# A change to a kernel

A Trainium2 kernel in raw Bass. Each change is traced through the code before it is run; then its result is given, and at the end why.

## The inputs

From the reference program:

~~~python
kernel_name = 'mk_hybrid_d1_jaxref_r8_6e7c26'
~~~

The reference program's inputs, by name, type and shape:

~~~text
L0_attn_a_x: float32 [32, 256, 128]
L0_attn_a_Wq: float32 [128, 128]
L0_attn_a_bq: float32 [128]
L0_attn_a_Wk: float32 [128, 128]
L0_attn_a_bk: float32 [128]
L0_attn_a_Wv: float32 [128, 128]
L0_attn_a_bv: float32 [128]
L0_attn_a_Wo: float32 [128, 128]
L0_attn_a_bo: float32 [128]
L0_attn_b_w_q: float32 [128, 128]
L0_attn_b_s_q: float32 []
L0_attn_b_b_q: float32 [128]
L0_attn_b_w_k: float32 [128, 128]
L0_attn_b_s_k: float32 []
L0_attn_b_b_k: float32 [128]
L0_attn_b_w_v: float32 [128, 128]
L0_attn_b_s_v: float32 []
L0_attn_b_b_v: float32 [128]
L0_attn_b_w_o: float32 [128, 128]
L0_attn_b_s_o: float32 []
L0_attn_b_b_o: float32 [128]
L0_ffn_W: float32 [128, 128]
L0_ffn_b: float32 [128]
L0_ffn_lora_down: float32 [4, 100]
L0_ffn_lora_up: float32 [50, 4]
L0_ffn_down_aux: float32 [100, 128]
L0_ffn_up_aux: float32 [128, 50]
~~~

## The kernel

This version passes the check below.

~~~python
import concourse.bass as bass
from concourse import mybir
from contextlib import ExitStack
TURNS, HALF = 64, 32
T, C, H, D = 256, 128, 16, 8
TT = T // 128
TERMS = [(0, 0), (0, 1), (0, 2), (1, 0), (1, 1), (2, 0)]
TERM_RUNS = [(0, 3), (1, 2), (2, 1)]
KMAX = 72
KALL = 74
SLOTS = H // 2
LN_EPS = 1e-5
FIRST, LAST = -5, TURNS + 3
UNROLL = 4
SEGMENTS = [(FIRST, 12, False), (7, 20, True), (27, 12, False), (39, 20, True), (59, 9, False)]
assert SEGMENTS[-1][0] + SEGMENTS[-1][1] - 1 == LAST
ST_BANK = [0, 1, 2] * 5 + [1]
ST_BEFORE = [max(j for j in range(-H, h) if ST_BANK[j % H] == ST_BANK[h]) for h in range(H)]
class Step:
    def __init__(self, c, i=None):
        self.c, self.i = c, i
    def has(self, off):
        return 0 <= self.c + off < TURNS
    def second(self, off):
        return self.c + off >= HALF
    def ring(self, off, size):
        return (self.c + off) % size
    def lin(self, per, off, extra=0):
        base = per * (self.c + off) + extra
        return base if self.i is None else self.i * (UNROLL * per) + base
def reach(eng, sem, n, per, off, extra=0):
    if per * (n.c + off) + extra > 0:
        eng.wait_ge(sem, n.lin(per, off, extra))
def reach_all(eng, n, *targets):
    values = [(sem, n.lin(per, off, extra)) for sem, per, off, extra in targets if per * (n.c + off) + extra > 0]
    if n.i is not None:
        values = [(sem, eng.to_reg(value)) for sem, value in values]
    for sem, value in values:
        eng.wait_ge(sem, value)
def steps(eng, body):
    for first, count, looped in SEGMENTS:
        if looped:
            with eng.Fori(0, count // UNROLL) as i:
                for u in range(UNROLL):
                    body(Step(first + u, i))
        else:
            for c in range(first, first + count):
                body(Step(c))
PACKS = {
    "pack_first": [("ident", 128, 128), ("wqT0", 128, 128), ("wkT0", 128, 128), ("cols0", 128, 3), ("cols1", 128, 3),
                   ("lo_downT", 100, 4), ("aux_down", 100, 128), ("lo_upT", 4, 50), ("aux_upT", 50, 128),
                   ("wfT", 128, 128)],
    "pack_second": [("cos_t", 128, 512), ("sin_t", 128, 512), ("wqT1", 128, 128), ("wkT1", 128, 128)]
                   + [(f"{w}{a}{r}", 128, 128) for a in range(2)
                      for w, r in (("wvT", ""), ("woT", ""), ("woP", 0), ("woP", 1))],
    "pack_rows": [("bo0", 128, 128), ("bo1", 128, 128), ("bf", 128, 128), ("scal", 128, 4)],
}
def build(nc, io, out):
    F32, BF16 = mybir.dt.float32, mybir.dt.bfloat16
    ALU, ACT, AX = mybir.AluOpType, mybir.ActivationFunctionType, mybir.AxisListType.X
    ctx = ExitStack()
    with ctx:
        def sb(name, shape, dt=F32):
            return ctx.enter_context(nc.sbuf_tensor(name, shape, dt))
        def sem(name):
            return ctx.enter_context(nc.semaphore(name))
        mid = nc.dram_tensor("mid", [HALF, T, C], F32, kind="Internal").ap()
        parts_dram = nc.dram_tensor("parts_dram", [2, 3, 2, 128, T], BF16, kind="Internal").ap()
        rsum_dram = nc.dram_tensor("rsum_dram", [128, 32], F32, kind="Internal").ap()
        packed = {}
        for name, fields in PACKS.items():
            tile = sb(name, [128, sum(width for _, _, width in fields)])
            at = 0
            for field, rows, width in fields:
                packed[field] = tile[0:rows, at:at + width]
                at += width
            packed[name] = tile[:, :]
        ident, wfT = packed["ident"], packed["wfT"]
        cos_t, sin_t = (packed[f].rearrange("p (w t) -> p w t", w=2) for f in ("cos_t", "sin_t"))
        wqT, wkT, wvT, woT, cols, bo_rows = ([packed[f"{f}{a}"] for a in range(2)]
                                             for f in ("wqT", "wkT", "wvT", "woT", "cols", "bo"))
        woP = [[packed[f"woP{a}{r}"] for r in range(2)] for a in range(2)]
        bf_rows, scal = packed["bf"], packed["scal"]
        lo_downT, aux_down, lo_upT, aux_upT = (packed[f] for f in ("lo_downT", "aux_down", "lo_upT", "aux_upT"))
        bv_rep = sb("bv_rep", [128, 2, 128])
        lo1 = sb("lo1", [4, 128])
        lo2 = sb("lo2", [50, 128])
        half_neg = sb("half_neg", [128, TT])
        xa = sb("xa", [128, 2, 2, TT, C])
        xr = sb("xr", [128, 2, 2, TT, C])
        x2 = sb("x2", [128, 2, 2, TT, C])
        xn = sb("xn", [128, TT, C])
        xnT = sb("xnT", [128, 4, T])
        qk_raw = sb("qk_raw", [128, 2, T])
        qk_swap = sb("qk_swap", [128, 2, T])
        qk_cos = sb("qk_cos", [128, 2, T])
        qk = sb("qk", [128, 2, 2, T])
        rest = sb("rest", [128, 2, T])
        part = sb("part", [128, 3, 2, T], BF16)
        qs = sb("qs", [KALL + 22, 4, H, T], BF16)
        ks = sb("ks", [KALL + 22, 4, H, T], BF16)
        mx = sb("mx", [128, 2, TT, H])
        mrow = sb("mrow", [H, 2, 2, T], BF16)
        vpad = sb("vpad", [128, 2, TT, 2, 8, 32])
        pt = sb("pt", [128, 4, 4, TT, T])
        o_sb = sb("o_sb", [128, 2, 2, T])
        rs = sb("rs", [128, 32])
        rinv = sb("rinv", [128, 32])
        rb = sb("rb", [128, 2, T])
        ctxn = sb("ctxn", [128, 2, T])
        xb = sb("xb", [128, TT, C])
        x1 = sb("x1", [128, TT, C])
        x1b = sb("x1b", [128, TT, C])
        x1n = sb("x1n", [128, TT, C])
        x1nT = sb("x1nT", [128, T])
        st1 = sb("st1", [128, TT, 6])
        mv1 = sb("mv1", [128, TT, 2])
        ve1 = sb("ve1", [128, TT])
        rstd1 = sb("rstd1", [128, TT])
        st2 = sb("st2", [128, TT, 6])
        mv2 = sb("mv2", [128, TT, 2])
        ve2 = sb("ve2", [128, TT])
        rstd2 = sb("rstd2", [128, TT])
        ps_st = ctx.enter_context(nc.psum_tensor("ps_st", [128, 3, TT, T], F32))
        ps_mx = ctx.enter_context(nc.psum_tensor("ps_mx", [128, 2, TT, T], F32))
        ps_pv = ctx.enter_context(nc.psum_tensor("ps_pv", [128, 2, T], F32))
        ps_small = ctx.enter_context(nc.psum_tensor("ps_small", [128, 2, 512], F32))
        consts_in, fill_in = sem("consts_in"), sem("fill_in")
        setup_pe, setup_dve, setup_pool = sem("setup_pe"), sem("setup_dve"), sem("setup_pool")
        xa_in = sem("xa_in")
        xr_in = sem("xr_in")
        x2_out = sem("x2_out")
        parts_out = sem("parts_out")
        stacks_in = sem("stacks_in")
        mrows_in = sem("mrows_in")
        rsum_in = sem("rsum_in")
        rinv_out = sem("rinv_out")
        rb_in = sem("rb_in")
        aggr1, aggr2 = sem("aggr1"), sem("aggr2")
        stats1, ve1_ok, rstd1_ok, xn_ok = sem("stats1"), sem("ve1_ok"), sem("rstd1_ok"), sem("xn_ok")
        xnT_ps, xnT_ok = sem("xnT_ps"), sem("xnT_ok")
        qk_ps, qk_ok, rope_a, rope_ok = sem("qk_ps"), sem("qk_ok"), sem("rope_a"), sem("rope_ok")
        part1_ok, part2_ok, rest_ok, parts_ok = sem("part1_ok"), sem("part2_ok"), sem("rest_ok"), sem("parts_ok")
        v_ps, v_ok = sem("v_ps"), sem("v_ok")
        mx_ps = sem("mx_ps")
        mx_ok = sem("mx_ok")
        mrow_ps, mrow1_ok, mrow2_ok = sem("mrow_ps"), sem("mrow1_ok"), sem("mrow2_ok")
        st_ps = sem("st_ps")
        exp_ok = sem("exp_ok")
        pv_ps = sem("pv_ps")
        o_ok, rinv_ok, norm_ok = sem("o_ok"), sem("rinv_ok"), sem("norm_ok")
        y_ps, xb_ok, x1_ok, x1b_ok = sem("y_ps"), sem("xb_ok"), sem("x1_ok"), sem("x1b_ok")
        stats2, ve2_ok, rstd2_ok, x1n_ok = sem("stats2"), sem("ve2_ok"), sem("rstd2_ok"), sem("x1n_ok")
        x1nT_ps, x1nT_ok = sem("x1nT_ps"), sem("x1nT_ok")
        z_ps, x2_ok = sem("z_ps"), sem("x2_ok")
        SMALL = {"xnT": (4, xnT_ok), "mrow": (1, mrow2_ok), "qk": (4, qk_ok), "x1nT": (-3, x1nT_ok),
                 "y": (-2, x1_ok), "v": (1, v_ok), "z": (-3, x2_ok)}
        ORDER = list(SMALL)
        def small(n, name, later=0):
            return ps_small[:, (n.c - later + ORDER.index(name)) % 2]
        def small_bank_free(eng, n, name):
            for at in range(ORDER.index(name) - 2, -3 * len(ORDER), -2):
                off, reader = SMALL[ORDER[at % len(ORDER)]]
                off += at // len(ORDER)
                if n.has(off):
                    return reach(eng, reader, n, 1, off + 1)
        block = ctx.enter_context(nc.Block())
        N_CONST = 16 * len(PACKS)
        N_FIXED = 10
        def pair_of(tensor, n, off):
            view = tensor.rearrange("(g two) (i p) c -> p g two i c", two=2, p=128)
            base = (n.c + off) // 2 % (HALF // 2)
            if n.i is None:
                return view[:, base]
            return view[:, bass.ds(n.i * (UNROLL // 2) + base, 1)].rearrange("p g two i c -> p (g two) i c")
        @block.sync
        def _(sp):
            sp.dma_start(xa[:, 0], pair_of(io["x"], Step(FIRST), -FIRST)).then_inc(xa_in, 16)
            sp.dma_start(packed["pack_first"], io["pack_first"]).then_inc(consts_in, 16)
            sp.dma_start(packed["pack_rows"], io["pack_rows"].partition_broadcast(128)).then_inc(consts_in, 16)
            rows = KALL - 48
            for stack, value in ((qs, 0), (ks, 1)):
                sp.dma_start(stack[48:KALL], io["fill"][value].partition_broadcast(rows)
                             .unsqueeze(1).broadcast_to((rows, 4, H * T))).then_inc(fill_in, 16)
            sp.dma_start(packed["pack_second"], io["pack_second"]).then_inc(consts_in, 16)
            def load_x(n, off, to, done):
                sp.dma_start(to[:, (n.c + off) // 2 % 2], pair_of(mid if n.second(off) else io["x"], n, off)
                             ).then_inc(done, 16)
            def step(n):
                load_xa, load_xr = n.c % 2 and n.has(5) and n.c > FIRST, n.c % 2 and n.has(-1)
                store = n.c % 2 and n.has(-4)
                waits = []
                if n.has(1):
                    waits += [(mrows_in, 32, 1, 0), (mrow1_ok, 1, 2, 0), (mrow2_ok, 1, 2, 0)]
                if load_xa:
                    waits += [(xa_in, 8, 5, 0), (xn_ok, 1, 3, 0)]
                    if n.second(5):
                        waits += [(x2_out, 8, 7 - HALF, 0)]
                if load_xr:
                    waits += [(xr_in, 8, -1, 0), (xb_ok, 1, -3, 0)]
                reach_all(sp, n, *waits)
                if n.has(1):
                    for i in range(2):
                        sp.dma_start(qs[KMAX + i:KMAX + i + 1, n.ring(1, 4)], mrow[:, n.ring(1, 2), i]
                                     ).then_inc(mrows_in, 16)
                if load_xa:
                    load_x(n, 5, xa, xa_in)
                if load_xr:
                    load_x(n, -1, xr, xr_in)
                waits = []
                if n.has(-1):
                    waits += [(rsum_in, 32, -1, 0), (o_ok, 1, 0, 0), (rinv_ok, 1, -1, 0)]
                if store:
                    waits += [(x2_out, 8, -5, 0), (x2_ok, 1, -3, 0)]
                reach_all(sp, n, *waits)
                if n.has(-1):
                    for i in range(2):
                        sp.dma_start(rs[64 * i:64 * i + 64, :], o_sb[16 + i:128:32, n.ring(-1, 2)]
                                     ).then_inc(rsum_in, 16)
                if store:
                    sp.dma_start(pair_of(out if n.second(-4) else mid, n, -5), x2[:, (n.c - 5) // 2 % 2]
                                 ).then_inc(x2_out, 16)
                if n.has(3):
                    reach_all(sp, n, (parts_ok, 1, 4, 0), (stacks_in, 96, 3, 0))
                    sp.dma_start(parts_dram[n.ring(3, 2)].rearrange("s w p t -> p (s w) t"),
                                 part[:, :, :, :].rearrange("p s w t -> p (s w) t")).then_inc(parts_out, 16)
                    reach_all(sp, n,
                              (parts_out, 16, 4, 0),
                              (st_ps, 16, 0, 0))
                    src = parts_dram[n.ring(3, 2)].rearrange("s w (d h) t -> s w d (h t)", d=D)
                    row = 0
                    for a, many in TERM_RUNS:
                        q_src = src[a:a + 1, 0].broadcast_to((many, D, H * T))
                        sp.dma_start(qs[row:row + many * D, n.ring(3, 4)], q_src).then_inc(stacks_in, 16)
                        sp.dma_start(ks[row:row + many * D, n.ring(3, 4)], src[0:many, 1]).then_inc(stacks_in, 16)
                        row += many * D
                if n.has(-1):
                    reach_all(sp, n, (rinv_ok, 1, 0, 0), (rb_in, 32, -1, 0))
                    sp.dma_start(rsum_dram, rinv[:, :]).then_inc(rinv_out, 16)
                    reach_all(sp, n, (rinv_out, 16, 0, 0), (norm_ok, 1, -1, 0))
                    back = rsum_dram.rearrange("(i j c) n -> i j (c n)", i=2, j=4)
                    for i in range(2):
                        sp.dma_start(rb[i:128:2], back[i].unsqueeze(1).broadcast_to((4, 16, 512))
                                     ).then_inc(rb_in, 16)
            steps(sp, step)
            sp.wait_ge(x2_out, 8 * TURNS)
        @block.gpsimd
        def _(pool):
            fixed = [(half_neg[:, :], -0.5), (vpad[:, :, :, :, :, :], 0.0)]
            fixed += [(vpad[:, ring, s, i, :, 16 + i:32:2], 1.0)
                      for i in range(2) for ring in range(2) for s in range(TT)]
            assert len(fixed) == N_FIXED
            for done, (place, value) in enumerate(fixed):
                nc.gpsimd.memset(place, value).then_inc(setup_pool, 1)
                pool.wait_ge(setup_pool, done + 1)
            pool.wait_ge(setup_dve, 5)
            def step(n):
                if n.has(-3):
                    reach(pool, ve2_ok, n, 1, -2)
                    nc.gpsimd.tensor_tensor(rstd2[:, :], ve2[:, :], half_neg[:, :], ALU.pow).then_inc(rstd2_ok, 1)
                if n.has(3):
                    now = qk[:, n.ring(3, 2)]
                    reach(pool, part1_ok, n, 1, 4)
                    nc.gpsimd.tensor_tensor(part[:, 1], now, part[:, 0], ALU.subtract)
                    nc.gpsimd.tensor_tensor(rest[:, :, :], now, part[:, 0], ALU.subtract).then_inc(rest_ok, 1)
                    reach(pool, rest_ok, n, 1, 4)
                    nc.gpsimd.tensor_tensor(part[:, 2], rest[:, :, :], part[:, 1], ALU.subtract).then_inc(parts_ok, 1)
                if n.has(-2):
                    reach(pool, rb_in, n, 32, -1)
                    reach(pool, y_ps, n, 1, -2)
                    nc.gpsimd.tensor_tensor(ctxn[:, :, :], o_sb[:, n.ring(-2, 2)], rb[:, :, :], ALU.mult
                                            ).then_inc(norm_ok, 1)
                    if n.c % 2 == 0:
                        reach(pool, xr_in, n, 8, 0)
                    reach(pool, x1_ok, n, 1, -2)
                    bias = bo_rows[int(n.second(-2))].unsqueeze(1).broadcast_to((128, TT, C))
                    nc.gpsimd.tensor_tensor(xb[:, :, :], xr[:, (n.c - 2) // 2 % 2, n.c % 2], bias, ALU.add
                                            ).then_inc(xb_ok, 1)
                if n.has(-3):
                    reach(pool, x2_ok, n, 1, -3)
                    nc.gpsimd.tensor_tensor(x1b[:, :, :], x1[:, :, :],
                                            bf_rows.unsqueeze(1).broadcast_to((128, TT, C)), ALU.add
                                            ).then_inc(x1b_ok, 1)
                if n.has(5):
                    reach(pool, ve1_ok, n, 1, 6)
                    nc.gpsimd.tensor_tensor(rstd1[:, :], ve1[:, :], half_neg[:, :], ALU.pow).then_inc(rstd1_ok, 1)
                if n.has(4) and not n.second(4):
                    reach(pool, qk_ok, n, 1, 5)
                    nc.gpsimd.tensor_tensor(qk_cos[:, :, :], qk_raw[:, :, :], cos_t, ALU.mult)
                    nc.gpsimd.tensor_tensor(qk_swap[:, :, :], qk_swap[:, :, :], sin_t, ALU.mult).then_inc(rope_a, 1)
                    reach(pool, rope_a, n, 1, 5)
                    nc.gpsimd.tensor_tensor(qk[:, n.ring(4, 2)], qk_cos[:, :, :], qk_swap[:, :, :], ALU.add
                                            ).then_inc(rope_ok, 1)
            steps(pool, step)
        @block.scalar
        def _(act):
            act.wait_ge(consts_in, N_CONST)
            act.wait_ge(setup_pool, N_FIXED)
            act.wait_ge(setup_dve, 5)
            def qk_out(n, w, half):
                src = small(n, "qk")[:, w * T:(w + 1) * T]
                if n.second(4):
                    return nc.scalar.activation(qk[:, n.ring(4, 2), w], src, ACT.Identity, scale=scal[:, w:w + 1],
                                                bias=cols[1][:, w:w + 1])
                if half == 0:
                    return nc.scalar.activation(qk_raw[:, w], src, ACT.Identity, bias=cols[0][:, w:w + 1])
                to, of = (slice(0, 64), slice(64, 128)) if half == 1 else (slice(64, 128), slice(0, 64))
                return nc.scalar.activation(qk_swap[to, w], src[of], ACT.Identity, bias=cols[0][of, w:w + 1])
            def step(n):
                for h in range(H):
                    if n.has(0):
                        u = h // 4
                        act.wait_ge(st_ps, n.lin(16, 0, h + 1))
                        if h % 4 == 0:
                            reach(act, pv_ps, n, 4, -1, u + 1)
                        nc.scalar.activation(pt[:, u, h % 4], ps_st[:, ST_BANK[h]], ACT.Exp,
                                             scale=float(D) ** -0.5).then_inc(exp_ok, 1)
                    if h == 1 and n.has(4):
                        reach(act, xnT_ps, n, 1, 5)
                        reach(act, v_ps, n, 1, 1)
                        nc.scalar.activation(xnT[:, n.ring(4, 4)], small(n, "xnT")[:, 0:T], ACT.Copy
                                             ).then_inc(xnT_ok, 1)
                    if h == 3 and n.has(1):
                        reach(act, mrow_ps, n, 1, 2)
                        reach(act, mrows_in, n, 32, 0)
                        nc.scalar.activation(mrow[:, n.ring(1, 2), 0], small(n, "mrow")[0:H, 0:T], ACT.Copy
                                             ).then_inc(mrow1_ok, 1)
                    if h == 4 and n.has(-1):
                        reach(act, pv_ps, n, 4, 0)
                        reach(act, norm_ok, n, 1, -2)
                        nc.scalar.activation(o_sb[:, n.ring(-1, 2)], ps_pv[:, :, :], ACT.Copy).then_inc(o_ok, 1)
                    if n.has(4) and n.second(4) and h == 5:
                        reach(act, qk_ps, n, 1, 5)
                        reach(act, parts_ok, n, 1, 3)
                        qk_out(n, 0, 0)
                        qk_out(n, 1, 0).then_inc(qk_ok, 1)
                    if n.has(4) and not n.second(4) and h in (5, 6, 8):
                        if h == 5:
                            reach(act, qk_ps, n, 1, 5)
                            reach(act, rope_ok, n, 1, 4)
                        lot = (5, 6, 8).index(h)
                        qk_out(n, 0, lot)
                        last = qk_out(n, 1, lot)
                        if lot == 2:
                            last.then_inc(qk_ok, 1)
                    if h == 7 and n.has(-3):
                        reach(act, x1nT_ps, n, 1, -2)
                        reach(act, z_ps, n, 1, -3)
                        nc.scalar.activation(x1nT[:, :], small(n, "x1nT")[:, 0:T], ACT.Copy).then_inc(x1nT_ok, 1)
                    if h == 13 and n.has(1):
                        reach(act, v_ps, n, 1, 2)
                        reach(act, pv_ps, n, 4, 0)
                        scale = scal[:, 2:3] if n.second(1) else 1.0
                        src = small(n, "v")[:, 0:TT * C].rearrange("p (s i h d) -> p s i h d", s=TT, i=2, h=8)
                        for i in range(2):
                            last = nc.scalar.activation(vpad[:, n.ring(1, 2), :, i, :, i:16:2], src[:, :, i],
                                                        ACT.Identity, scale=scale)
                        last.then_inc(v_ok, 1)
            steps(act, step)
        @block.vector
        def _(dve):
            dve.wait_ge(consts_in, N_CONST)
            dve.wait_ge(setup_pe, 1)
            nc.vector.tensor_copy(lo1[:, :], ps_small[0:4, 0, 0:128]).then_inc(setup_dve, 1)
            for a in range(2):
                nc.vector.tensor_copy(bv_rep[:, a], cols[a][:, 2:3].broadcast_to((128, 128)))
            dve.wait_ge(setup_pe, 2)
            nc.vector.tensor_copy(lo2[:, :], ps_small[0:50, 0, 0:128]).then_inc(setup_dve, 1)
            dve.wait_ge(setup_pe, 3)
            nc.vector.tensor_tensor(wfT, ps_small[:, 0, 0:128], wfT, ALU.add).then_inc(setup_dve, 1)
            dve.wait_ge(setup_pe, 4)
            nc.vector.tensor_tensor(bo_rows[0], ps_small[:, 0, 0:128], bo_rows[0], ALU.add).then_inc(setup_dve, 1)
            nc.vector.scalar_tensor_tensor(bo_rows[1], ps_small[:, 0, 128:256], scal[:, 3:4], bo_rows[1],
                                           ALU.mult, ALU.add).then_inc(setup_dve, 1)
            def statistics(x, stat, done):
                for i in range(TT):
                    last = nc.vector.bn_stats(stat[:, i, :], x[:, i, :])
                last.then_inc(done, 1)
            def variance(stat, mv, ve, n, off, stats_sem, aggr_sem, ve_sem):
                for i in range(TT):
                    last = nc.vector.bn_aggr(mv[:, i, :], stat[:, i, :])
                last.then_inc(aggr_sem, 1)
                reach(dve, aggr_sem, n, 1, off, 1)
                nc.vector.tensor_scalar(ve[:, :], mv[:, :, 1], LN_EPS, None, ALU.add).then_inc(ve_sem, 1)
            def tiles(bank):
                return bank[:, 0:TT * C].rearrange("p (i c) -> p i c", i=TT)
            def step(n):
                xa_now = xa[:, (n.c + 5) // 2 % 2, (n.c + 5) % 2]
                for h in range(H):
                    if h == 9 and n.has(5):
                        reach(dve, stats1, n, 1, 6)
                    if h == 15 and n.has(-2):
                        reach(dve, stats2, n, 1, -1)
                    if n.has(2):
                        if h == 0:
                            reach(dve, mrow_ps, n, 1, 1)
                        dve.wait_ge(mx_ps, n.lin(16, 2, h + 1))
                        nc.vector.tensor_reduce(mx[:, n.ring(2, 2), :, h], ps_mx[:, h % 2], AX, ALU.max,
                                                negate=True).then_inc(mx_ok, 1)
                    if h == 0 and n.has(-4):
                        reach(dve, x1b_ok, n, 1, -3)
                        reach(dve, z_ps, n, 1, -3)
                        if n.c % 2 == 0:
                            reach(dve, x2_out, n, 8, -6)
                        nc.vector.tensor_tensor(x2[:, (n.c - 4) // 2 % 2, n.c % 2], tiles(small(n, "z", 1)),
                                                x1b[:, :, :], ALU.add).then_inc(x2_ok, 1)
                    if h == 0 and n.has(3):
                        if n.second(3):
                            reach(dve, qk_ok, n, 1, 4)
                        else:
                            reach(dve, rope_ok, n, 1, 4)
                        reach(dve, parts_out, n, 16, 3)
                        nc.vector.tensor_copy(part[:, 0], qk[:, n.ring(3, 2)]).then_inc(part1_ok, 1)
                    if h == 2 and n.has(-3):
                        reach(dve, rstd2_ok, n, 1, -2)
                        reach(dve, x1nT_ps, n, 1, -3)
                        for i in range(TT):
                            last = nc.vector.tensor_scalar(x1n[:, i], x1[:, i], mv2[:, i, 0:1], rstd2[:, i:i + 1],
                                                           ALU.subtract, ALU.mult)
                        last.then_inc(x1n_ok, 1)
                    if h == 4 and n.has(1):
                        reach(dve, mrow1_ok, n, 1, 2)
                        nc.vector.tensor_tensor(mrow[:, n.ring(1, 2), 1], small(n, "mrow")[0:H, 0:T],
                                                mrow[:, n.ring(1, 2), 0], ALU.subtract).then_inc(mrow2_ok, 1)
                    if h == 7 and n.has(5):
                        if n.c % 2:
                            reach(dve, xa_in, n, 8, 7)
                        statistics(xa_now, st1, stats1)
                    if h == 9 and n.has(5):
                        variance(st1, mv1, ve1, n, 5, stats1, aggr1, ve1_ok)
                    if h == 10 and n.has(-1):
                        reach(dve, rsum_in, n, 32, 0)
                        reach(dve, rinv_out, n, 16, -1)
                        nc.vector.reciprocal(rinv[:, :], rs[:, :]).then_inc(rinv_ok, 1)
                    if h == 12 and n.has(-2):
                        reach(dve, y_ps, n, 1, -1)
                        reach(dve, xb_ok, n, 1, -1)
                        reach(dve, x1b_ok, n, 1, -2)
                        y = tiles(small(n, "y"))
                        if n.second(-2):
                            nc.vector.scalar_tensor_tensor(x1[:, :, :], y, scal[:, 3:4], xb[:, :, :],
                                                           ALU.mult, ALU.add).then_inc(x1_ok, 1)
                        else:
                            nc.vector.tensor_tensor(x1[:, :, :], y, xb[:, :, :], ALU.add).then_inc(x1_ok, 1)
                    if h == 13 and n.has(-2):
                        reach(dve, x1_ok, n, 1, -1)
                        statistics(x1, st2, stats2)
                    if h == 14 and n.has(5):
                        reach(dve, rstd1_ok, n, 1, 6)
                        reach(dve, xnT_ps, n, 1, 5)
                        for i in range(TT):
                            last = nc.vector.tensor_scalar(xn[:, i], xa_now[:, i], mv1[:, i, 0:1], rstd1[:, i:i + 1],
                                                           ALU.subtract, ALU.mult)
                        last.then_inc(xn_ok, 1)
                    if h == 15 and n.has(-2):
                        variance(st2, mv2, ve2, n, -2, stats2, aggr2, ve2_ok)
            steps(dve, step)
        @block.tensor
        def _(pe):
            mm = nc.tensor.matmul
            pe.wait_ge(consts_in, N_CONST)
            mm(ps_small[0:4, 0, 0:128], lo_downT, aux_down, start=True, stop=True).then_inc(setup_pe, 1)
            pe.wait_ge(setup_dve, 1)
            mm(ps_small[0:50, 0, 0:128], lo_upT, lo1[:, :], start=True, stop=True).then_inc(setup_pe, 1)
            pe.wait_ge(setup_dve, 2)
            mm(ps_small[:, 0, 0:128], lo2[:, :], aux_upT, start=True, stop=True).then_inc(setup_pe, 1)
            pe.wait_ge(setup_dve, 3)
            for a in range(2):
                last = mm(ps_small[:, 0, a * 128:a * 128 + 128], bv_rep[:, a], woT[a], start=True, stop=True)
            last.then_inc(setup_pe, 1)
            pe.wait_ge(setup_dve, 5)
            pe.wait_ge(fill_in, 32)
            pe.wait_ge(setup_pool, N_FIXED)
            def key_major_scores(n, h):
                if h == 0:
                    reach(pe, mrows_in, n, 32, 1)
                reach(pe, exp_ok, n, 16, 0, ST_BEFORE[h] + 1)
                r = n.ring(0, 4)
                for s in range(TT):
                    last = mm(ps_st[:, ST_BANK[h], s], ks[0:KALL, r, h, s * 128:s * 128 + 128],
                              qs[0:KALL, r, h, :], start=True, stop=True)
                last.then_inc(st_ps, 1)
            def token_major_scores(n, h):
                if h == 0:
                    reach(pe, stacks_in, n, 96, 3)
                r = n.ring(2, 4)
                reach(pe, mx_ok, n, 16, 2, h - 1)
                for i in range(TT):
                    last = mm(ps_mx[:, h % 2, i], qs[0:KMAX, r, h, i * 128:i * 128 + 128],
                              ks[0:KMAX, r, h, :], start=True, stop=True)
                last.then_inc(mx_ps, 1)
            def times_v(n, off, u, s):
                i, r = u % 2, u // 2
                if s == 0:
                    reach(pe, exp_ok, n, 16, off, 4 * u + 4)
                    if u == 0:
                        reach(pe, v_ok, n, 1, off + 1)
                        reach(pe, o_ok, n, 1, off)
                for j in range(4):
                    last = mm(ps_pv[32 * j:32 * j + 32, r], vpad[:, n.ring(off, 2), s, i, r * 4 + j, :],
                              pt[:, u, j, s], start=(i == 0 and s == 0), stop=(i == 1 and s == 1))
                if s == 1:
                    last.then_inc(pv_ps, 1)
            def small_product(n, name):
                off, _ = SMALL[name]
                if not n.has(off):
                    return
                bank, a = small(n, name), int(n.second(off))
                small_bank_free(pe, n, name)
                if name == "xnT":
                    reach(pe, xn_ok, n, 1, 5)
                    for i in range(TT):
                        last = nc.tensor.transpose(bank[:, i * 128:i * 128 + 128], xn[:, i], ident)
                    last.then_inc(xnT_ps, 1)
                if name == "mrow":
                    reach(pe, mx_ok, n, 16, 2)
                    for i in range(TT):
                        last = nc.tensor.transpose(bank[0:H, i * 128:i * 128 + 128], mx[:, n.ring(1, 2), i, :], ident)
                    last.then_inc(mrow_ps, 1)
                if name == "qk":
                    reach(pe, xnT_ok, n, 1, 5)
                    for w, weight in enumerate((wqT, wkT)):
                        last = mm(bank[:, w * T:(w + 1) * T], weight[a], xnT[:, n.ring(4, 4)], start=True, stop=True)
                    last.then_inc(qk_ps, 1)
                if name == "x1nT":
                    reach(pe, x1n_ok, n, 1, -2)
                    for i in range(TT):
                        last = nc.tensor.transpose(bank[:, i * 128:i * 128 + 128], x1n[:, i], ident)
                    last.then_inc(x1nT_ps, 1)
                if name == "y":
                    reach(pe, norm_ok, n, 1, -1)
                    for i in range(TT):
                        for r in range(2):
                            last = mm(bank[:, i * C:i * C + C], ctxn[:, r, i * 128:i * 128 + 128], woP[a][r],
                                      start=(r == 0), stop=(r == 1))
                    last.then_inc(y_ps, 1)
                if name == "v":
                    for i in range(TT):
                        last = mm(bank[:, i * C:i * C + C], xnT[:, n.ring(1, 4), i * 128:i * 128 + 128], wvT[a],
                                  start=True, stop=True)
                    last.then_inc(v_ps, 1)
                if name == "z":
                    reach(pe, x1nT_ok, n, 1, -2)
                    for i in range(TT):
                        last = mm(bank[:, i * C:i * C + C], x1nT[:, i * 128:i * 128 + 128], wfT,
                                  start=True, stop=True)
                    last.then_inc(z_ps, 1)
            AT_SLOT = {0: "xnT", 1: "mrow", 2: "qk", 3: "x1nT", 5: "y", 6: "v", 7: "z"}
            def step(n):
                for k in range(SLOTS):
                    for h in (2 * k, 2 * k + 1):
                        if n.has(0):
                            key_major_scores(n, h)
                        if h % 2 == 0 and k in AT_SLOT:
                            small_product(n, AT_SLOT[k])
                        if n.has(2):
                            token_major_scores(n, h)
                    if k >= 2 and n.has(0):
                        times_v(n, 0, (k - 2) // 2, k % 2)
                    if k < 2 and n.has(-1):
                        times_v(n, -1, 3, k)
            steps(pe, step)
def kernel(**inputs):
    import numpy as np
    import concourse.bacc as bacc
    from concourse.bass_utils import run_bass_kernel_spmd
    g = {k: np.asarray(v) for k, v in inputs.items()}
    a, b, f = "L0_attn_a_", "L0_attn_b_", "L0_ffn_"
    names = [(a + "Wq", a + "Wk", a + "Wv", a + "Wo", a + "bq", a + "bk", a + "bv", a + "bo"),
             (b + "w_q", b + "w_k", b + "w_v", b + "w_o", b + "b_q", b + "b_k", b + "b_v", b + "b_o")]
    qk_order = np.array([8 * h + d for d in range(8) for h in range(16)])
    head = lambda i, r, j: 4 * (2 * r + i) + j
    v_order = np.array([8 * head(i, r, j) + d for i in range(2) for r in range(2) for j in range(4) for d in range(8)])
    inv_freq = (1.0 / 10000.0 ** (np.arange(0, 8, 2, dtype=np.float32) / 8)).astype(np.float32)
    angle = np.arange(256, dtype=np.float32)[None, :] * inv_freq[:, None]
    cos_t = np.repeat(np.cos(angle), 16, axis=0)
    sin_t = np.repeat(np.sin(angle), 16, axis=0)
    cos_t = np.concatenate([cos_t, cos_t]).astype(np.float32)
    sin_t = np.concatenate([-sin_t, sin_t]).astype(np.float32)
    fields = {
        "ident": np.eye(128, dtype=np.float32),
        "cos_t": np.concatenate([cos_t, cos_t], axis=1), "sin_t": np.concatenate([sin_t, sin_t], axis=1),
        "wfT": g[f + "W"].T, "lo_downT": g[f + "lora_down"].T, "aux_down": g[f + "down_aux"],
        "lo_upT": g[f + "lora_up"].T, "aux_upT": g[f + "up_aux"].T, "bf": g[f + "b"],
        "scal": np.stack([g[b + "s_q"], g[b + "s_k"], g[b + "s_v"], g[b + "s_o"]]).reshape(4),
    }
    for n, (wq, wk, wv, wo, bq, bk, bv, bo) in enumerate(names):
        fields[f"wqT{n}"] = g[wq][qk_order].T
        fields[f"wkT{n}"] = g[wk][qk_order].T
        fields[f"wvT{n}"] = g[wv][v_order].T
        fields[f"woT{n}"] = g[wo].T
        fields[f"cols{n}"] = np.stack([g[bq][qk_order], g[bk][qk_order], g[bv]], axis=1)
        fields[f"bo{n}"] = g[bo]
        for r in range(2):
            padded = np.zeros((128, 128), np.float32)
            for i in range(2):
                for j in range(4):
                    padded[32 * j + i:32 * j + 16:2] = g[wo].T[8 * head(i, r, j):8 * head(i, r, j) + 8]
            fields[f"woP{n}{r}"] = padded
    arrays = {"x": g[a + "x"],
              "fill": np.stack([np.zeros(H * T), np.ones(H * T)]).astype(mybir.dt.np(mybir.dt.bfloat16))}
    for name, pack in PACKS.items():
        if name == "pack_rows":
            arrays[name] = np.concatenate([fields[field] for field, _, _ in pack])
            continue
        tile = np.zeros((128, sum(width for _, _, width in pack)), np.float32)
        at = 0
        for field, rows, width in pack:
            tile[0:rows, at:at + width] = fields[field]
            at += width
        arrays[name] = tile
    arrays = {f"in_{k}": np.ascontiguousarray(v) for k, v in arrays.items()}
    nc = bacc.Bacc("TRN2", target_bir_lowering=False, num_devices=1)
    io = {k[3:]: nc.dram_tensor(k, v.shape, mybir.dt.from_np(v.dtype), kind="ExternalInput").ap()
          for k, v in arrays.items()}
    out = nc.dram_tensor("out", (32, 256, 128), mybir.dt.float32, kind="ExternalOutput").ap()
    build(nc, io, out)
    r = run_bass_kernel_spmd(nc, [arrays], core_ids=[0])
    return r.results[0]["out"]
~~~

## The check

Each version is built for the chip and then run in the instruction-level simulator with its race detector on. The run must end, and the outputs must be finite and agree with the reference within bounds. A version can fail by a data race, a semaphore race, a deadlock, NaN or inf, wrong values, a read of memory that it has not written, or a refusal by the build. The simulator fills memory that was never written with NaN and refuses most reads of bytes that still belong to an earlier tile.

## Change 1, to the kernel above

~~~diff
--- before.py
+++ after.py
@@ -12,7 +12,7 @@
 LN_EPS = 1e-5
 FIRST, LAST = -5, TURNS + 3
 UNROLL = 4
-SEGMENTS = [(FIRST, 12, False), (7, 20, True), (27, 12, False), (39, 20, True), (59, 9, False)]
+SEGMENTS = [(FIRST, 11, False), (6, 20, True), (26, 11, False), (37, 20, True), (57, 11, False)]
 assert SEGMENTS[-1][0] + SEGMENTS[-1][1] - 1 == LAST
 ST_BANK = [0, 1, 2] * 5 + [1]
 ST_BEFORE = [max(j for j in range(-H, h) if ST_BANK[j % H] == ST_BANK[h]) for h in range(H)]
@@ -140,7 +140,7 @@
         stats1, ve1_ok, rstd1_ok, xn_ok = sem("stats1"), sem("ve1_ok"), sem("rstd1_ok"), sem("xn_ok")
         xnT_ps, xnT_ok = sem("xnT_ps"), sem("xnT_ok")
         qk_ps, qk_ok, rope_a, rope_ok = sem("qk_ps"), sem("qk_ok"), sem("rope_a"), sem("rope_ok")
-        part1_ok, part2_ok, rest_ok, parts_ok = sem("part1_ok"), sem("part2_ok"), sem("rest_ok"), sem("parts_ok")
+        rest_ok, parts_ok = sem("rest_ok"), sem("parts_ok")
         v_ps, v_ok = sem("v_ps"), sem("v_ok")
         mx_ps = sem("mx_ps")
         mx_ok = sem("mx_ok")
@@ -187,15 +187,19 @@
                 sp.dma_start(to[:, (n.c + off) // 2 % 2], pair_of(mid if n.second(off) else io["x"], n, off)
                              ).then_inc(done, 16)
             def step(n):
-                load_xa, load_xr = n.c % 2 and n.has(5) and n.c > FIRST, n.c % 2 and n.has(-1)
+                load_xa, load_xr = n.c % 2 == 0 and n.has(6), n.c % 2 and n.has(-1)
                 store = n.c % 2 and n.has(-4)
                 waits = []
+                if n.has(3):
+                    reach_all(sp, n, (parts_ok, 1, 4, 0), (stacks_in, 96, 3, 0))
+                    sp.dma_start(parts_dram[n.ring(3, 2)].rearrange("s w p t -> p (s w) t"),
+                                 part[:, :, :, :].rearrange("p s w t -> p (s w) t")).then_inc(parts_out, 16)
                 if n.has(1):
                     waits += [(mrows_in, 32, 1, 0), (mrow1_ok, 1, 2, 0), (mrow2_ok, 1, 2, 0)]
                 if load_xa:
-                    waits += [(xa_in, 8, 5, 0), (xn_ok, 1, 3, 0)]
-                    if n.second(5):
-                        waits += [(x2_out, 8, 7 - HALF, 0)]
+                    waits += [(xa_in, 8, 6, 0), (xn_ok, 1, 4, 0)]
+                    if n.second(6):
+                        waits += [(x2_out, 8, 8 - HALF, 0)]
                 if load_xr:
                     waits += [(xr_in, 8, -1, 0), (xb_ok, 1, -3, 0)]
                 reach_all(sp, n, *waits)
@@ -204,7 +208,7 @@
                         sp.dma_start(qs[KMAX + i:KMAX + i + 1, n.ring(1, 4)], mrow[:, n.ring(1, 2), i]
                                      ).then_inc(mrows_in, 16)
                 if load_xa:
-                    load_x(n, 5, xa, xa_in)
+                    load_x(n, 6, xa, xa_in)
                 if load_xr:
                     load_x(n, -1, xr, xr_in)
                 waits = []
@@ -221,9 +225,6 @@
                     sp.dma_start(pair_of(out if n.second(-4) else mid, n, -5), x2[:, (n.c - 5) // 2 % 2]
                                  ).then_inc(x2_out, 16)
                 if n.has(3):
-                    reach_all(sp, n, (parts_ok, 1, 4, 0), (stacks_in, 96, 3, 0))
-                    sp.dma_start(parts_dram[n.ring(3, 2)].rearrange("s w p t -> p (s w) t"),
-                                 part[:, :, :, :].rearrange("p s w t -> p (s w) t")).then_inc(parts_out, 16)
                     reach_all(sp, n,
                               (parts_out, 16, 4, 0),
                               (st_ps, 16, 0, 0))
@@ -260,7 +261,10 @@
                     nc.gpsimd.tensor_tensor(rstd2[:, :], ve2[:, :], half_neg[:, :], ALU.pow).then_inc(rstd2_ok, 1)
                 if n.has(3):
                     now = qk[:, n.ring(3, 2)]
-                    reach(pool, part1_ok, n, 1, 4)
+                    if n.second(3):
+                        reach(pool, qk_ok, n, 1, 4)
+                    else:
+                        reach(pool, rope_ok, n, 1, 4)
                     nc.gpsimd.tensor_tensor(part[:, 1], now, part[:, 0], ALU.subtract)
                     nc.gpsimd.tensor_tensor(rest[:, :, :], now, part[:, 0], ALU.subtract).then_inc(rest_ok, 1)
                     reach(pool, rest_ok, n, 1, 4)
@@ -289,7 +293,9 @@
                     nc.gpsimd.tensor_tensor(qk_cos[:, :, :], qk_raw[:, :, :], cos_t, ALU.mult)
                     nc.gpsimd.tensor_tensor(qk_swap[:, :, :], qk_swap[:, :, :], sin_t, ALU.mult).then_inc(rope_a, 1)
                     reach(pool, rope_a, n, 1, 5)
-                    nc.gpsimd.tensor_tensor(qk[:, n.ring(4, 2)], qk_cos[:, :, :], qk_swap[:, :, :], ALU.add
+                    nc.gpsimd.tensor_tensor(qk[:, n.ring(4, 2)], qk_cos[:, :, :], qk_swap[:, :, :], ALU.add)
+                    reach(pool, parts_out, n, 16, 4)
+                    nc.gpsimd.tensor_tensor(part[:, 0], qk_cos[:, :, :], qk_swap[:, :, :], ALU.add
                                             ).then_inc(rope_ok, 1)
             steps(pool, step)
         @block.scalar
@@ -297,14 +303,15 @@
             act.wait_ge(consts_in, N_CONST)
             act.wait_ge(setup_pool, N_FIXED)
             act.wait_ge(setup_dve, 5)
-            def qk_out(n, w, half):
+            def qk_out(n, w, lot):
                 src = small(n, "qk")[:, w * T:(w + 1) * T]
                 if n.second(4):
-                    return nc.scalar.activation(qk[:, n.ring(4, 2), w], src, ACT.Identity, scale=scal[:, w:w + 1],
+                    to = part[:, 0, w] if lot == 1 else qk[:, n.ring(4, 2), w]
+                    return nc.scalar.activation(to, src, ACT.Identity, scale=scal[:, w:w + 1],
                                                 bias=cols[1][:, w:w + 1])
-                if half == 0:
+                if lot == 0:
                     return nc.scalar.activation(qk_raw[:, w], src, ACT.Identity, bias=cols[0][:, w:w + 1])
-                to, of = (slice(0, 64), slice(64, 128)) if half == 1 else (slice(64, 128), slice(0, 64))
+                to, of = (slice(0, 64), slice(64, 128)) if lot == 1 else (slice(64, 128), slice(0, 64))
                 return nc.scalar.activation(qk_swap[to, w], src[of], ACT.Identity, bias=cols[0][of, w:w + 1])
             def step(n):
                 for h in range(H):
@@ -329,19 +336,19 @@
                         reach(act, pv_ps, n, 4, 0)
                         reach(act, norm_ok, n, 1, -2)
                         nc.scalar.activation(o_sb[:, n.ring(-1, 2)], ps_pv[:, :, :], ACT.Copy).then_inc(o_ok, 1)
-                    if n.has(4) and n.second(4) and h == 5:
-                        reach(act, qk_ps, n, 1, 5)
-                        reach(act, parts_ok, n, 1, 3)
-                        qk_out(n, 0, 0)
-                        qk_out(n, 1, 0).then_inc(qk_ok, 1)
-                    if n.has(4) and not n.second(4) and h in (5, 6, 8):
+                    if n.has(4) and h in (5, 6, 8)[:2 if n.second(4) else 3]:
                         if h == 5:
                             reach(act, qk_ps, n, 1, 5)
-                            reach(act, rope_ok, n, 1, 4)
+                            if n.second(4):
+                                reach(act, parts_ok, n, 1, 3)
+                            else:
+                                reach(act, rope_ok, n, 1, 4)
+                        if n.second(4) and h == 6:
+                            reach(act, parts_out, n, 16, 4)
                         lot = (5, 6, 8).index(h)
                         qk_out(n, 0, lot)
                         last = qk_out(n, 1, lot)
-                        if lot == 2:
+                        if lot == (1 if n.second(4) else 2):
                             last.then_inc(qk_ok, 1)
                     if h == 7 and n.has(-3):
                         reach(act, x1nT_ps, n, 1, -2)
@@ -372,10 +379,10 @@
             nc.vector.tensor_tensor(bo_rows[0], ps_small[:, 0, 0:128], bo_rows[0], ALU.add).then_inc(setup_dve, 1)
             nc.vector.scalar_tensor_tensor(bo_rows[1], ps_small[:, 0, 128:256], scal[:, 3:4], bo_rows[1],
                                            ALU.mult, ALU.add).then_inc(setup_dve, 1)
-            def statistics(x, stat, done):
-                for i in range(TT):
-                    last = nc.vector.bn_stats(stat[:, i, :], x[:, i, :])
-                last.then_inc(done, 1)
+            def statistics(x, stat, done, tile):
+                last = nc.vector.bn_stats(stat[:, tile, :], x[:, tile, :])
+                if tile == TT - 1:
+                    last.then_inc(done, 1)
             def variance(stat, mv, ve, n, off, stats_sem, aggr_sem, ve_sem):
                 for i in range(TT):
                     last = nc.vector.bn_aggr(mv[:, i, :], stat[:, i, :])
@@ -387,7 +394,7 @@
             def step(n):
                 xa_now = xa[:, (n.c + 5) // 2 % 2, (n.c + 5) % 2]
                 for h in range(H):
-                    if h == 9 and n.has(5):
+                    if h == 6 and n.has(5):
                         reach(dve, stats1, n, 1, 6)
                     if h == 15 and n.has(-2):
                         reach(dve, stats2, n, 1, -1)
@@ -397,38 +404,33 @@
                         dve.wait_ge(mx_ps, n.lin(16, 2, h + 1))
                         nc.vector.tensor_reduce(mx[:, n.ring(2, 2), :, h], ps_mx[:, h % 2], AX, ALU.max,
                                                 negate=True).then_inc(mx_ok, 1)
-                    if h == 0 and n.has(-4):
-                        reach(dve, x1b_ok, n, 1, -3)
-                        reach(dve, z_ps, n, 1, -3)
-                        if n.c % 2 == 0:
-                            reach(dve, x2_out, n, 8, -6)
-                        nc.vector.tensor_tensor(x2[:, (n.c - 4) // 2 % 2, n.c % 2], tiles(small(n, "z", 1)),
-                                                x1b[:, :, :], ALU.add).then_inc(x2_ok, 1)
-                    if h == 0 and n.has(3):
-                        if n.second(3):
-                            reach(dve, qk_ok, n, 1, 4)
-                        else:
-                            reach(dve, rope_ok, n, 1, 4)
-                        reach(dve, parts_out, n, 16, 3)
-                        nc.vector.tensor_copy(part[:, 0], qk[:, n.ring(3, 2)]).then_inc(part1_ok, 1)
-                    if h == 2 and n.has(-3):
-                        reach(dve, rstd2_ok, n, 1, -2)
-                        reach(dve, x1nT_ps, n, 1, -3)
-                        for i in range(TT):
-                            last = nc.vector.tensor_scalar(x1n[:, i], x1[:, i], mv2[:, i, 0:1], rstd2[:, i:i + 1],
-                                                           ALU.subtract, ALU.mult)
-                        last.then_inc(x1n_ok, 1)
                     if h == 4 and n.has(1):
                         reach(dve, mrow1_ok, n, 1, 2)
                         nc.vector.tensor_tensor(mrow[:, n.ring(1, 2), 1], small(n, "mrow")[0:H, 0:T],
                                                 mrow[:, n.ring(1, 2), 0], ALU.subtract).then_inc(mrow2_ok, 1)
-                    if h == 7 and n.has(5):
-                        if n.c % 2:
+                    if h in (2, 3) and n.has(-3):
+                        if h == 2:
+                            reach(dve, rstd2_ok, n, 1, -2)
+                            reach(dve, x1nT_ps, n, 1, -3)
+                        last = nc.vector.tensor_scalar(x1n[:, h - 2], x1[:, h - 2], mv2[:, h - 2, 0:1],
+                                                       rstd2[:, h - 2:h - 1], ALU.subtract, ALU.mult)
+                        if h == 3:
+                            last.then_inc(x1n_ok, 1)
+                    if h in (1, 5) and n.has(5):
+                        if h == 1 and n.c % 2:
                             reach(dve, xa_in, n, 8, 7)
-                        statistics(xa_now, st1, stats1)
-                    if h == 9 and n.has(5):
+                        statistics(xa_now, st1, stats1, h // 4)
+                    if h == 6 and n.has(5):
                         variance(st1, mv1, ve1, n, 5, stats1, aggr1, ve1_ok)
-                    if h == 10 and n.has(-1):
+                    if h in (10, 11) and n.has(5):
+                        if h == 10:
+                            reach(dve, rstd1_ok, n, 1, 6)
+                            reach(dve, xnT_ps, n, 1, 5)
+                        last = nc.vector.tensor_scalar(xn[:, h - 10], xa_now[:, h - 10], mv1[:, h - 10, 0:1],
+                                                       rstd1[:, h - 10:h - 9], ALU.subtract, ALU.mult)
+                        if h == 11:
+                            last.then_inc(xn_ok, 1)
+                    if h == 9 and n.has(-1):
                         reach(dve, rsum_in, n, 32, 0)
                         reach(dve, rinv_out, n, 16, -1)
                         nc.vector.reciprocal(rinv[:, :], rs[:, :]).then_inc(rinv_ok, 1)
@@ -442,18 +444,19 @@
                                                            ALU.mult, ALU.add).then_inc(x1_ok, 1)
                         else:
                             nc.vector.tensor_tensor(x1[:, :, :], y, xb[:, :, :], ALU.add).then_inc(x1_ok, 1)
-                    if h == 13 and n.has(-2):
-                        reach(dve, x1_ok, n, 1, -1)
-                        statistics(x1, st2, stats2)
-                    if h == 14 and n.has(5):
-                        reach(dve, rstd1_ok, n, 1, 6)
-                        reach(dve, xnT_ps, n, 1, 5)
-                        for i in range(TT):
-                            last = nc.vector.tensor_scalar(xn[:, i], xa_now[:, i], mv1[:, i, 0:1], rstd1[:, i:i + 1],
-                                                           ALU.subtract, ALU.mult)
-                        last.then_inc(xn_ok, 1)
+                    if h in (13, 14) and n.has(-2):
+                        if h == 13:
+                            reach(dve, x1_ok, n, 1, -1)
+                        statistics(x1, st2, stats2, h - 13)
                     if h == 15 and n.has(-2):
                         variance(st2, mv2, ve2, n, -2, stats2, aggr2, ve2_ok)
+                    if h == 15 and n.has(-3):
+                        reach(dve, x1b_ok, n, 1, -2)
+                        reach(dve, z_ps, n, 1, -2)
+                        if n.c % 2:
+                            reach(dve, x2_out, n, 8, -5)
+                        nc.vector.tensor_tensor(x2[:, (n.c - 3) // 2 % 2, (n.c - 3) % 2], tiles(small(n, "z")),
+                                                x1b[:, :, :], ALU.add).then_inc(x2_ok, 1)
             steps(dve, step)
         @block.tensor
         def _(pe):
@@ -545,6 +548,8 @@
                         last = mm(bank[:, i * C:i * C + C], x1nT[:, i * 128:i * 128 + 128], wfT,
                                   start=True, stop=True)
                     last.then_inc(z_ps, 1)
+            QUADS_AT = [[(-1, 3, 0)], [(-1, 3, 1)], [], [(0, 0, 0)], [(0, 0, 1), (0, 1, 0)], [(0, 1, 1)],
+                        [(0, 2, 0)], [(0, 2, 1)]]
             AT_SLOT = {0: "xnT", 1: "mrow", 2: "qk", 3: "x1nT", 5: "y", 6: "v", 7: "z"}
             def step(n):
                 for k in range(SLOTS):
@@ -555,10 +560,9 @@
                             small_product(n, AT_SLOT[k])
                         if n.has(2):
                             token_major_scores(n, h)
-                    if k >= 2 and n.has(0):
-                        times_v(n, 0, (k - 2) // 2, k % 2)
-                    if k < 2 and n.has(-1):
-                        times_v(n, -1, 3, k)
+                    for off, u, s in QUADS_AT[k]:
+                        if n.has(off):
+                            times_v(n, off, u, s)
             steps(pe, step)
 def kernel(**inputs):
     import numpy as np
~~~

### Trace

**Step 1. Hunks.**
- `SEGMENTS`: loops now cover c=6..25 and c=37..56.
- `part1_ok` and `part2_ok` are removed.
- SP: the `xa` load moves to even c, offset 6 (`xa_in`, `xn_ok`, `x2_out`). The `part`→`parts_dram` store moves to the top of the step.
- Pool: the split waits on `qk_ok` or `rope_ok`. A second add writes `part[:, 0]` after `parts_out`.
- ACT: in the second half, h=5 writes `qk` and h=6 writes `part[:, 0, w]`.
- DVE: the `part[:, 0]` copy is removed with its waits on `qk_ok`/`rope_ok` and `parts_out`. `statistics` runs per tile. `x1n` is at h=2,3, the variance at 6, `rinv` at 9, `xn` at 10,11, `x2` at 15 with offset -3.
- PE: `QUADS_AT` places `times_v`.

**Step 2. Loop bounds.** The last step is 57+11-1=67=`LAST`. Do `has`, `second` and the `>0` tests hold constant inside a loop?
- Loop 1: `has(-4)` is true at 6, and `second(6)` at 25 gives 31, false. The lowest wait is `x2_out` at c=7, value 16.
- Loop 2: `second(-4)` at 37 gives 33, and `has(6)` at 56 gives 62.
- `pair_of` for `xa`: c=8, i=4 gives 7+8=15, and c=40, i=4 gives 23%16+8=15. Both stay inside 16 pairs.

**Step 3. `xa` load.** Even c loads turns c+6 and c+7. At c=-4 it waits `xa_in`≥16 and fills slot 1 with turns 2,3. At c=-2 it refills slot 0 after `xn_ok`≥2, so turns 0,1 are normalised.
- The DVE wait `reach(dve, xa_in, n, 8, 7)` gives 32 at c=-3, the second load. Each load waits for all earlier ones, so the count names one DMA.
- At c=26 it reads `mid` pair 0 after `x2_out`≥16. At c=56 it needs 256, the 16th store.
- The loads number 1+31=32.

**Step 4. Who writes `part[:, 0]` before its first read?** At c=-4 Pool writes it for turn 0 and raises `rope_ok` to 1. At c=-3, `reach(pool, rope_ok, n, 1, 4)` waits for 1.
- The `qk` add before it carries no increment. The Trainium skill (GPSIMD Engine Reference) states that each core serves its own 16 partitions, and warns of reads across cores between consecutive instructions. All these operands span partitions 0..127 elementwise, so each core reads what it wrote itself; what orders the read behind the `qk` add is Pool's wait for `rope_ok`, which is raised by the later Pool add.
- Overwrite: `reach(pool, parts_out, n, 16, 4)` needs the store of turn c+3. That store followed `parts_ok`≥c+4, so the Pool reads and the DMA read have ended.
- `part[:, 1]` and `part[:, 2]` are rewritten after `rope_ok`, which is raised behind that same wait. This replaces the removed DVE wait.

**Step 5. Second half and the seam.** At c=28, ACT h=5 waits `parts_ok`≥31 and writes `qk` slot 0, last read for turn 30. At h=6 it waits `parts_out`≥512, the store of turn 31, writes `part[:, 0]` and raises `qk_ok` to 33.
- Pool at c=28 uses `rope_ok`≥32, and at c=29 `qk_ok`≥33.
- The next store needs `parts_ok`≥33, which follows `qk_ok`=33, so ACT's wait has one possible source.
- The operands are an fp32 PSUM read and a bf16 SBUF write of [128,256], with pointer scale and bias. The narrow-write rule concerns PSUM outputs only.
- The residuals subtract the stored `part[:, 0]`, so the three parts still sum to `qk`.
- The "qk" bank is reused by "y" after `qk_ok`≥c+5, raised on ACT's last read.

**Step 6. Does ACT h=6 close a cycle?** It needs SP's first DMA of step c. That DMA needs `stacks_in` from SP step c-1 and `parts_ok` from Pool step c.
- Pool needs `ve2_ok`≥c-2 (DVE step c-1) and `qk_ok`≥c+4 (ACT step c-1).
- SP step c-1 ends on `rinv_ok` and `norm_ok` of step c-1, and `x2_ok`≥c-4 of step c-2.

Nothing there depends on ACT step c. SP's later `rs` loads need `o_ok` (ACT h=4) and `mrow2_ok` (DVE h=4), and feed DVE h=9, which lies further on.

**Step 7. DVE first norm.** `h // 4` gives tiles 0 and 1 for h=1 and 5, and `stats1` is raised at h=5. The wait for c+6 sits at the top of h=6, before `bn_aggr`.
- h=10 waits `rstd1_ok`≥c+6. Before that, Pool needs `rb_in`, `y_ps`≥c-2, `x1_ok`≥c-2 and `x2_ok`≥c-3, all from step c-1, then `ve1_ok` from h=6.
- `xn` is overwritten after `xnT_ps`≥c+5, PE slot 0.
- `mv1` is rewritten after the `stats1` wait, on an instruction queued behind the previous `xn` reads. The Trainium skill (PSUM — Partial Sum Buffer) states that the VectorE queue is strict FIFO.

**Step 8. DVE second norm.** `x1n` waits `rstd2_ok`≥c-2 and `x1nT_ps`≥c-3, and raises `x1n_ok` on tile 1. `x1` is rewritten at h=12 after `y_ps`. PE issues "y" after "x1nT", which waited on `x1n_ok`. `stats2` is raised at h=14 and awaited at the top of h=15. `rinv` keeps both of its waits.

**Step 9. `x2` one step earlier.** At c=3, turn 0 waits `x1b_ok`≥1 and `z_ps`≥1, and reads bank (3+6)%2=1, the bank `small_product` writes at c=3.
- "z" is issued at h=14, ahead of the `mx_ps` that DVE h=15 has just met. It needs `x1_ok` (h=12) and `x1nT_ok` (ACT h=7), so no cycle forms.
- At c=4 "mrow" takes bank 1, and `small_bank_free` yields `x2_ok`≥1.
- Pool rewrites `x1b` at c=4 after `x2_ok`≥1.
- At c=7, turn 4 reuses slot 0 after `x2_out`≥16, the store issued at c=5.
- Turn 63 is written at c=66, and the store at c=67 waits `x2_ok`≥64.

**Step 10. PE order.** The (u,s) sequence is (3,0),(3,1) of turn c-1, then (0,0),(0,1),(1,0),(1,1),(2,0),(2,1). All eight occur once per turn, and `pv_ps` gains 4 per turn. In the shared `ps_pv` bank, the r=1 `start` at u=2 comes after the r=0 group has ended.
- u=0 at k=3 waits `o_ok`≥c, from ACT h=4, which needs `pv_ps`≥4c from k=1.
- u=1 at k=4 needs `exp_ok`≥16c+8, and heads 0..7 were issued by k=3.
- u=2 at k=6 needs 12 heads, issued by k=5.

**Step 11. Weighing.** No unordered access, ambiguous wait, cycle, unwritten read or index error came out of the trace, and no buffer grows. The riskiest new access is ACT's write of `part[:, 0, w]`, closed by `reach(act, parts_out, n, 16, 4)`, a wait that Step 6 found free of a cycle. The version is forecast to pass.

Verdict before the run: it passes the check (chance of passing: 88 in 100).

### Result

The version passed the check.

## Why change 1 passed

A near version failed with a data race:

~~~text
PsumBankConflict: PSUM bank conflict (core 0): PE WRITE(ps_pv) and the earlier Activation READ(ps_pv) both use PSUM bank 5, partitions 0-31, and nothing orders them: the earlier instruction is Activation instruction #53 and engine PE is only synchronized with Activation instructions through #51.
Prior Instruction I-2209 : ACT Activation wait:S[pv_ps]>=2 out=[dt.float32@o_sb_set:[[1024, 128], [1, 256]]] in=[dt.float32@ps_pv_set:[[512, 128], [1, 256]], 0, 1, 0] func=ActivationFunctionType.Copy  update:S[o_ok]++1
[cut]
~~~

From that version to this one (the hunks that bear on the fault; 3 others are left out):

~~~diff
--- before.py
+++ after.py
@@ -333,11 +333,8 @@
                         nc.scalar.activation(mrow[:, n.ring(1, 2), 0], small(n, "mrow")[0:H, 0:T], ACT.Copy
                                              ).then_inc(mrow1_ok, 1)
-                    if h == 12 and n.has(0):
-                        reach(act, pv_ps, n, 4, 0, 2)
-                        reach(act, norm_ok, n, 1, -1)
-                        nc.scalar.activation(o_sb[:, n.ring(0, 2), 0], ps_pv[:, 0], ACT.Copy).then_inc(o_ok, 1)
                     if h == 4 and n.has(-1):
                         reach(act, pv_ps, n, 4, 0)
-                        nc.scalar.activation(o_sb[:, n.ring(-1, 2), 1], ps_pv[:, 1], ACT.Copy).then_inc(o_ok, 1)
+                        reach(act, norm_ok, n, 1, -2)
+                        nc.scalar.activation(o_sb[:, n.ring(-1, 2)], ps_pv[:, :, :], ACT.Copy).then_inc(o_ok, 1)
                     if n.has(4) and h in (5, 6, 8)[:2 if n.second(4) else 3]:
                         if h == 5:
@@ -502,6 +499,5 @@
                     if u == 0:
                         reach(pe, v_ok, n, 1, off + 1)
-                    if u % 2 == 0:
-                        reach(pe, o_ok, n, 2, off, r - 1)
+                        reach(pe, o_ok, n, 1, off)
                 for j in range(4):
                     last = mm(ps_pv[32 * j:32 * j + 32, r], vpad[:, n.ring(off, 2), s, i, r * 4 + j, :],
~~~

`ps_pv` is `[128, 2, T]` in fp32, 512 values per partition, so both halves r=0 and r=1 lie in one 2 KiB bank. The Trainium skill (PSUM — Partial Sum Buffer) states that two engines on one bank and quadrant collide even at disjoint columns, so the guard goes by bank. The message applies that rule.

The near version copied `ps_pv[:, 0]` at h=12 after `reach(act, pv_ps, n, 4, 0, 2)`, which matches "wait:S[pv_ps]>=2" on I-2209 at c=0. Its PE wait `reach(pe, o_ok, n, 2, off, r - 1)` asks for 2c at u=2, nothing at c=0, and u=3 has no wait on `o_ok`. The message cuts off the PE instruction; it is likely an r=1 matmul.

This version reads the bank once per turn. The h=4 copy waits `reach(act, pv_ps, n, 4, 0)`, value 4c, when u=3 of turn c-1 has ended. The next write, u=0 at k=3 in `QUADS_AT`, waits `reach(pe, o_ok, n, 1, off)`, value c, raised by that copy, and all later writes of the turn are issued behind it. Both lines stand in the earlier kernel too; moving u=0 from k=2 to k=3 keeps them valid. The chip was not run.

The trace in hindsight. Step 10 decided it: it treated `ps_pv` as one shared bank, found u=0 at k=3 waiting `o_ok`≥c from ACT h=4, and that copy waiting `pv_ps`≥4c from k=1. The recount finds one loose claim, in Step 2: `x2_out` at c=7 is the lowest wait by turns counted (two), not by value, since `reach(pool, x2_ok, n, 1, -3)` is 3 at c=6; that is still above 0, so the step's conclusion stands. Step 11 named ACT's write of `part[:, 0, w]` as the riskiest access, while the near version broke on the `ps_pv` bank. The pass settles, for the simulator only, Step 4's unsignalled Pool add into `qk` and Step 6's cycle question.

To carry over. When matmuls into a PSUM tensor are moved between slots, or its evacuation is split by columns, compute which bank each slice lies in. Check that every write after a read of that bank, in any column, is ordered behind that read, for instance by a wait on its semaphore or by another wait that implies it.
